# A change to a kernel

A Trainium2 kernel in raw Bass. Each change is traced through the code before it is run; then its result is given, and at the end why.

## The inputs

From the reference program:

~~~python
kernel_name = 'mk_lm_tower_d2_tok_ids1024_r4_09b19f'
~~~

The reference program's inputs, by name, type and shape:

~~~text
x: int32 [2, 1024]
L0_tok_W0: float32 [8000, 512]
L0_tok_W1: float32 [512, 256]
L0_attn_w_qkv: float32 [768, 256]
L0_attn_w_proj: float32 [256, 256]
L0_attn_b_proj: float32 [256]
L0_ffn_router_w: float32 [8, 256]
L0_ffn_router_b: float32 [8]
L0_ffn_gate_up_w: float32 [8, 512, 256]
L0_ffn_gate_up_b: float32 [8, 512]
L0_ffn_down_w: float32 [8, 256, 256]
L0_ffn_down_b: float32 [8, 256]
L1_attn_Wq: float32 [256, 256]
L1_attn_Wk: float32 [256, 256]
L1_attn_Wv: float32 [256, 256]
L1_attn_Wo: float32 [256, 256]
L1_ffn_w1: float32 [1024, 256]
L1_ffn_b1: float32 [1024]
L1_ffn_w2: float32 [256, 1024]
L1_ffn_b2: float32 [256]
~~~

## The kernel

This version passes the check below. Parts that the changes do not touch are left out, as marked.

~~~python
from contextlib import ExitStack
import concourse.bass as bass
from concourse import mybir
F32 = mybir.dt.float32
F32R = mybir.dt.float32r
BF16 = mybir.dt.bfloat16
I32 = mybir.dt.int32
U32 = mybir.dt.uint32
ALU = mybir.AluOpType
ACT = mybir.ActivationFunctionType
AX = mybir.AxisListType
P = 128
# ... lines 13 to 15 left out
def lm_tower(nc, ids, W0, w1_tok, wqkv0, wproj0, bproj0, router_w, router_b, expert_w, gate_up_b,
             down_b, wqkv1, wproj1, w1, b1, w2, b2, out):
    NT = ids.shape[1]
    VOCAB, KD = W0.shape
    D = out.shape[1]
    B = 2
    TB = NT // B
    T = TB * P
    KT = KD // P
    KC = D // P
# ... lines 26 to 28 left out
    NE = router_w.shape[2]
# ... lines 30 to 42 left out
    scratch = nc.dram_tensor("qk_parts", (2, 2, 3, B * D, T), BF16, kind="Internal").ap()
    with ExitStack() as ctx:
# ... lines 45 to 53 left out
        ps = ctx.enter_context(nc.psum_tensor("ps", [P, 8, 512], F32))
        h = sb("h", [P, NT, D])
        w1t_sb = sb("w1t_sb", [P, KT, D])
        wqkv_sb = [sb(f"wqkv_sb{n}", [P, KC, 3 * D]) for n in range(2)]
        wproj_sb = [sb(f"wproj_sb{n}", [P, KC, D]) for n in range(2)]
        bproj_sb = sb("bproj_sb", [P, D])
        rw_sb = sb("rw_sb", [P, KC, NE])
        rb_sb = sb("rb_sb", [P, NE])
        gub_sb = sb("gub_sb", [P, NE, 4])
        sgb_sb = sb("sgb_sb", [P, NE, 4])
        upb_sb = sb("upb_sb", [P, NE, 4])
        dnb_sb = sb("dnb_sb", [NE, D])
        w1T = [sb(f"w1T{n}", [P, KC, HC * P], F32R) for n in range(2)]
        w2T = [sb(f"w2T{n}", [P, HC, D], F32R) for n in range(2)]
        b1_sb = sb("b1_sb", [P, HC])
        b2_sb = sb("b2_sb", [P, D])
        ids_sb = sb("ids_sb", [P, NT], I32)
# ... lines 71 to 90 left out
        def embed_phase():
            with ExitStack() as scope:
                rows = sb("rows", [P, TB, KD], scope=scope)
                rowsT = sb("rowsT", [P, 2, KD], scope=scope)
                raw_w1 = sb("raw_w1", [P, HC, D], scope=scope)
                raw_w2 = sb("raw_w2", [P, KC, HC * P], scope=scope)
                sgn_w1 = sb("sgn_w1", [P, HC, D], scope=scope)
                sgn_w2 = sb("sgn_w2", [P, KC, HC * P], scope=scope)
                alpha = sb("alpha", [P, HC + KC], scope=scope)
                idf = sb("idf", [P, NT], scope=scope)
                idn = sb("idn", [P, NT], scope=scope)
                idc = sb("idc", [P, NT], U32, scope=scope)
                tok_scale = sb("tok_scale", [P, NT], scope=scope)
                block = scope.enter_context(nc.Block())
                @block.sync
                def _(sp):
# ... lines 107 to 111 left out
                    for dst, src in ((wqkv_sb[1], wqkv1), (wproj_sb[0], wproj0), (wproj_sb[1], wproj1),
                                     (rw_sb, router_w), (gub_sb, gate_up_b), (dnb_sb, down_b),
# ... lines 114 to 118 left out
                def _(pool):
# ... lines 120 to 132 left out
                    for b in range(B):
                        for t in range(TB):
                            pool.wait_ge(rows_T, 1 + b * (t + 1))
                            nc.gpsimd.indirect_dma_start(
                                rows[:, t, :], None, W0,
                                bass.IndirectOffsetOnAxis(ap=idc[:, b * TB + t:b * TB + t + 1], axis=0),
# ... lines 139 to 144 left out
                def _(dve):
# ... lines 146 to 149 left out
                    nc.vector.tensor_scalar(idn[:], idf[:], 0.0, float(VOCAB), ALU.is_lt,
                                            ALU.mult).then_inc(id_step, 1)
                    nc.vector.tensor_scalar(tok_scale[:], idf[:], 0.0, float(D) ** 0.5, ALU.not_equal,
                                            ALU.mult).then_inc(id_step, 1)
                    dve.wait_ge(id_step, 1 + 3)
                    nc.vector.tensor_tensor(idn[:], idn[:], idf[:], ALU.add).then_inc(id_step, 1)
# ... lines 156 to 159 left out
                    nc.vector.tensor_reduce(alpha[:, 0:HC], raw_w1[:], AX.X, ALU.add,
                                            apply_absolute_value=True).then_inc(alpha_step, 1)
                    nc.vector.tensor_reduce(alpha[:, HC:HC + KC], raw_w2[:], AX.X, ALU.add,
                                            apply_absolute_value=True).then_inc(alpha_step, 1)
                    dve.wait_ge(alpha_step, 1 + 2)
                    nc.vector.tensor_scalar(alpha[:, 0:HC], alpha[:, 0:HC], 1.0 / D, None,
                                            ALU.mult).then_inc(alpha_step, 1)
                    nc.vector.tensor_scalar(alpha[:, HC:HC + KC], alpha[:, HC:HC + KC], 1.0 / (HC * P), None,
                                            ALU.mult).then_inc(alpha_step, 1)
# ... lines 169 to 178 left out
                    for n, (sg, w, al) in enumerate(parts):
                        dve.wait_ge(sign_done, 1 + 2 + (1 if n < HC else 2))
                        nc.vector.scalar_tensor_tensor(sg, sg, al, w, ALU.mult, ALU.add).then_inc(eff_done, 1)
# ... lines 182 to 189 left out
                    nc.vector.tensor_scalar(sgb_sb[:], gub_sb[:], 1.702, None, ALU.mult)
                    nc.vector.tensor_scalar(upb_sb[:], gub_sb[:], 1.0, None, ALU.add)
                @block.tensor
                def _(pe):
                    pe.wait_ge(const_made, 1 + 9)
                    pe.wait_ge(w_in["tok"], 1 + 16)
                    with pe.Fori(0, B) as b:
                        for t in range(TB + 1):
# ... lines 198 to 204 left out
                            if t >= 1:
                                pe.wait_ge(rows_Tc, 1 + TB * b + t)
                                pe.wait_ge(h_ready, 1 + TB * b + max(t - 2, 0))
                                for k in range(KT):
                                    last = nc.tensor.matmul(ps[:, 2 + (t - 1) % 2, 0:D],
# ... lines 210 to 222 left out
                def _(act):
                    act.wait_ge(ids_ready, 1 + 1)
                    with act.Fori(0, B) as b:
                        for t in range(TB + 1):
# ... lines 227 to 231 left out
                            if t >= 1:
                                act.wait_ge(emb_done, 1 + TB * b + t)
                                plain(act)
                                nc.scalar.activation(h[:, b * TB + t - 1, :], ps[:, 2 + (t - 1) % 2, 0:D], ACT.Copy,
                                                     scale=tok_scale[:, bass.ds(b * TB + t - 1, 1)]).then_inc(h_ready, 1)
# ... lines 237 to 241 left out
        def ln_vector(dve, n, b, xn):
# ... lines 243 to 252 left out
            for t in range(TB):
                nc.vector.tensor_scalar(xn[:, t, :], h[:, b * TB + t, :], mv[:, t, 0:1], rsd[:, t:t + 1],
                                        ALU.subtract, ALU.mult).then_inc(xn_done, 1)
# ... lines 256 to 283 left out
        def qkv_phase(layer, v_all, stacks):
            with ExitStack() as scope:
                xn = sb(f"xn{layer}", [P, TB, D], scope=scope)
# ... lines 287 to 294 left out
                def _(dve):
                    for b in range(B):
                        ln_vector(dve, n0 + b, b, xn)
                    with dve.Fori(0, B) as b:
                        m = b + m0
                        for u in range(NF):
                            dve.wait_ge(qk_hi, 1 + NF * m + u + 1)
                            nc.vector.scalar_tensor_tensor(rest[:, u % 2, :], ps[:, 4 + u % 2, :], factor(u),
                                                           splits[:, u % 2, 0, :], ALU.mult,
# ... lines 304 to 310 left out
                def _(act):
# ... lines 312 to 320 left out
                    def v_out(b):
                        for t in range(TB):
                            act.wait_ge(v_ps, 1 + TB * (m0 + b) + t + 1)
                            nc.scalar.activation(v_all[:, t, b * D:(b + 1) * D], ps[:, 6 + t % 2, 0:D],
# ... lines 325 to 334 left out
                def _(pe):
                    def qk(b):
                        m = m0 + b
                        pe.wait_ge(xT_done, 1 + 4 * (n0 + b + 1))
                        for u in range(NF):
                            qk, f, c = u // 4, u // 2 % 2, u % 2
                            pe.wait_ge(qk_r, 1 + max(NF * m + u - 1, 0))
                            for k in range(KC):
                                last = nc.tensor.matmul(ps[:, 4 + u % 2, :],
                                                        wqkv_sb[layer][:, k, qk * D + f * P:qk * D + (f + 1) * P],
# ... lines 345 to 347 left out
                    def v(b):
                        for t in range(TB):
                            pe.wait_ge(v_done, 1 + max(TB * (m0 + b) + t - 1, 0))
                            for k in range(KC):
                                last = nc.tensor.matmul(ps[:, 6 + t % 2, 0:D], xT[:, b, k, t * P:(t + 1) * P],
                                                        wqkv_sb[layer][:, k, 2 * D:3 * D],
# ... lines 354 to 366 left out
                def _(sp):
                    for b in range(B):
                        m = m0 + b
                        for u in range(NF):
                            qk, f, c = u // 4, u // 2 % 2, u % 2
                            sp.wait_ge(qk_lo, 1 + NF * m + u + 1)
                            dst = scratch[layer, qk, :, b * D + f * P:b * D + (f + 1) * P, c * 512:(c + 1) * 512]
# ... lines 374 to 379 left out
                if layer == 0:
                    @block.gpsimd
                    def _(pool):
                        pool.wait_ge(w_in["rest"], 1 + 16 * 10)
                        with pool.Fori(0, B) as b:
                            pool.wait_ge(xn_done, 1 + TB * (b + 1))
                            for t in range(TB):
                                nc.gpsimd.tensor_tensor(h[:, b * TB + t, :], h[:, b * TB + t, :], bproj_sb[:],
                                                        ALU.add).then_inc(res_bias, 1)
# ... lines 389 to 392 left out
        def load_stack(sp, layer, it, i, stacks):
            for qk, parts in ((0, Q_PARTS), (1, K_PARTS)):
                for r, part in enumerate(parts):
                    src = scratch[layer, qk, part, bass.ds(it * CW, CW), :]
# ... lines 397 to 403 left out
        def copy_values(it, i, vg, v_all):
            nc.gpsimd.tensor_copy(vg[:, i, :, :, 0:HD], v_all[:, :, bass.ds(it * CW, CW)].rearrange(
# ... lines 406 to 452 left out
        def dve_norm(dve, layer, n, it, qc, bank, dsum, rden, attn):
            o = ps[:, bank, :].rearrange("p (i j c) -> p i j c", i=4, j=4)
            dve.wait_ge(o_ps, 1 + QC * n + qc + 1)
            nc.vector.tensor_scalar(dsum[:], o[:, :, :, HD], 1e-9 if layer == 0 else 0.0, None,
                                    ALU.add).then_inc(dsum_done, 1)
# ... lines 458 to 460 left out
            nc.vector.tensor_tensor(
                attn[:, qc * 4:qc * 4 + 4, bass.ds(it * CW, CW)].rearrange("p i (j d) -> p i j d", j=4), o[:, :, :, 0:HD],
                rden[:].rearrange("p i (j o) -> p i j o", o=1).to_broadcast((P, 4, 4, HD)),
                ALU.mult).then_inc(attn_done, 1)
        def turn(step, lag, after):
            return [qc for qc in range(QC) if step == OF_STRIP[LAST[qc]][-1] + lag + after]
        def reach(n):
            return 1 + (max(n, 0) if isinstance(n, int) else n)
        def values_used(n, u, size):
            if u >= size:
                return NS * n + UNITS[u - size][0] + 1
            return 0 if isinstance(n, int) and n == 0 else NS * (n - 1) + UNITS[u - size + NU][0] + 1
# ... lines 473 to 494 left out
        def softplus_attention(v_all, stacks, attn):
            LAG, NP = 7, 10
            TAIL = NP + 1
            with ExitStack() as scope:
# ... lines 499 to 516 left out
                def _(pe):
                    def step(it, rnd, i, s):
                        if s == 0:
                            pe.wait_ge(stack_in[0][i], 1 + 16 * 12 * (rnd + 1))
                        if s < NU:
                            pe.wait_ge(mx_done, reach(NU * it + s - 2))
# ... lines 523 to 552 left out
                def _(dve):
                    def step(it, rnd, i, s):
# ... lines 555 to 559 left out
                        if 0 <= v < NU:
# ... lines 561 to 565 left out
                            if SQ[v] == "dve":
                                dve.wait_ge(mx_done, 1 + NU * it + v + 1)
                                nc.vector.tensor_tensor(pr, pr, pr, ALU.mult).then_inc(sq_done["dve"], 1)
# ... lines 569 to 572 left out
                def _(pool):
# ... lines 574 to 576 left out
                    def step(it, rnd, i, s):
                        if s < NU and SQ[s] == "pool":
                            pr = filled(probs[:, s % NP], s)
                            pool.wait_ge(mx_done, 1 + NU * it + s + 1)
                            nc.gpsimd.tensor_tensor(pr, pr, pr, ALU.mult).then_inc(sq_done["pool"], 1)
                        if s == TAIL and not (isinstance(it, int) and it >= NG - 2):
# ... lines 583 to 586 left out
        def proj_phase(layer, attn):
            with ExitStack() as scope:
                attnT = sb(f"attnT{layer}", [P, 2, KC, 512], scope=scope)
                block = scope.enter_context(nc.Block())
                NQ = NT // 4
                @block.tensor
                def _(pe):
                    for n in range(NQ + 1):
                        if n < NQ:
                            for k in range(KC):
                                pe.wait_ge(at_done, 1 + KC * (NQ * layer + max(n - 1, 0)))
                                for i in range(4):
                                    b, t = n * 4 // TB, n * 4 % TB + i
                                    src = attn[:, t, b * D + k * P:b * D + (k + 1) * P]
                                    last = nc.tensor.transpose(ps[:, KC * (n % 2) + k, i * P:(i + 1) * P], src, ident[:])
                                last.then_inc(at_ps, 1)
                        if n >= 1:
                            pe.wait_ge(at_done, 1 + KC * (NQ * layer + n))
                            for i in range(4):
                                t = (n - 1) * 4 + i
                                pe.wait_ge(proj_done, 1 + NT * layer + max(t - 3, 0))
                                for k in range(KC):
                                    last = nc.tensor.matmul(ps[:, 4 + t % 4, 0:D],
# ... lines 610 to 613 left out
                def _(act):
                    for n in range(NQ):
                        for k in range(KC):
                            act.wait_ge(at_ps, 1 + KC * (NQ * layer + n) + k + 1)
                            act.wait_ge(proj_ps, 1 + NT * layer + 4 * max(n - 1, 0))
# ... lines 619 to 621 left out
                def _(dve):
                    for t in range(NT):
                        dve.wait_ge(proj_ps, 1 + NT * layer + t + 1)
                        nc.vector.tensor_tensor(h[:, t, :], h[:, t, :], ps[:, 4 + t % 4, 0:D],
                                                ALU.add).then_inc(proj_done, 1)
        rw_split, r_ps, r_step, top_done, cw_exp, cw_done, cwT_ps, cwT_done, db_ps, db_done = (
            sem(n) for n in ("rw_split", "r_ps", "r_step", "top_done", "cw_exp", "cw_done", "cwT_ps", "cwT_done",
                             "db_ps", "db_done"))
        gu_ps, sig_done, up_done, g_done, ga_done, a_done, ah_done, al_done, dn_ps, dn_done = (
            sem(n) for n in ("gu_ps", "sig_done", "up_done", "g_done", "ga_done", "a_done", "ah_done", "al_done",
                             "dn_ps", "dn_done"))
        rT_ps, rT_done = sem("rT_ps"), sem("rT_done")
        wh_done, wl_done = sem("wh_done"), sem("wl_done")
        ew_in = [sem("ew_in0"), sem("ew_in1")]
        NCH = NT // 4
        GUC = KC * 2 * KC * P
        WC = GUC + 2 * D
        def products(dst, lhs, rhs, n_k, stop=True):
            terms = [(k, a, b) for k in range(n_k) for a, b in ((0, 0), (1, 0), (0, 1))]
            for n, (k, a, b) in enumerate(terms):
                last = nc.tensor.matmul(dst, lhs(a, k), rhs(b, k), start=(n == 0), stop=(n == len(terms) - 1))
            return last
        def over_experts(eng, hidden, down, split):
            def expert(e, rnd, par, last):
                for c in range(NCH):
                    if c < NCH - 1:
                        hidden(e, par, c + 1)
                    elif not last:
                        hidden(e + 1, 1 - par, 0)
                    if c == 1 and not last:
                        split(e + 1, rnd + par, 1 - par)
                    down(e, par, c)
            with eng.Fori(0, NE // 2 - 1) as rnd:
                for par in range(2):
                    expert(2 * rnd + par, rnd, par, False)
            expert(NE - 2, NE // 2 - 1, 0, False)
            expert(NE - 1, NE // 2 - 1, 1, True)
        def nothing(*_):
            pass
        def experts_phase():
            with ExitStack() as scope:
                xn = sb("ffn_xn", [P, TB, D], scope=scope)
                x_hl = [sb(f"ffn_x{n}", [P, KC, NT * P], F32R, scope=scope) for n in range(2)]
                rw_hl = [sb(f"rw{n}", [P, KC, NE], F32R, scope=scope) for n in range(2)]
                raw = sb("expert_raw", [P, 2, WC], scope=scope)
                w_hl = [sb(f"expert_w{n}", [P, 2, WC], F32R, scope=scope) for n in range(2)]
                a_hl = [sb(f"expert_a{n}", [P, 2, 2, 512], F32R, scope=scope) for n in range(2)]
                a_sb = sb("expert_a", [P, 2, 512], scope=scope)
                sig = sb("sig", [P, 2, 512], scope=scope)
                upc = sb("upc", [P, 2, 512], scope=scope)
                gc = sb("gc", [P, 2, 512], scope=scope)
                rs = sb("rs", [P, NT, NE], scope=scope)
                top_v = sb("top_v", [P, NT, NE], scope=scope)
                top_i = sb("top_i", [P, NT, NE], U32, scope=scope)
                top_f = sb("top_f", [P, NT, NE], scope=scope)
                gap = sb("gap", [P, 4, NT], scope=scope)
                pick = sb("pick", [P, NT, NE], scope=scope)
                cw = sb("cw", [P, NT, NE], scope=scope)
                cwT = sb("cwT", [NE, NCH, 512], scope=scope)
                rT = sb("rT", [NE, NCH, 512], scope=scope)
                block = scope.enter_context(nc.Block())
                LN_BANKS = ((0, 1, 2, 3), (4, 5, 6, 7))
                guw = [w[:, :, 0:GUC].rearrange("p s (k f) -> p s k f", k=KC) for w in w_hl]
                dnw = [w[:, :, GUC:WC].rearrange("p s (k d) -> p s k d", k=2) for w in w_hl]
                def rows_bc(ap):
                    return ap.rearrange("p (t o) -> p t o", o=1).to_broadcast((P, NT, NE))
                @block.sync
                def _(sp):
                    for e in range(2):
                        sp.dma_start(raw[:, e, :], expert_w[e, :, :]).then_inc(ew_in[e], 16)
                    with sp.Fori(0, NE // 2 - 1) as rnd:
                        for par in range(2):
                            sp.wait_ge(wl_done, 1 + 2 * rnd + par + 1)
                            sp.dma_start(raw[:, par, :], expert_w[2 * rnd + par + 2, :, :]).then_inc(ew_in[par], 16)
                @block.gpsimd
                def _(pool):
                    def split(e, rnd, par):
                        pool.wait_ge(wh_done, 1 + e + 1)
                        nc.gpsimd.tensor_tensor(w_hl[1][:, par, :], raw[:, par, :],
                                                w_hl[0][:, par, :].bitcast(F32), ALU.subtract).then_inc(wl_done, 1)
                    def hidden(e, par, c):
                        for hc in range(2):
                            pool.wait_ge(ah_done, 1 + 2 * (NCH * e + c) + hc + 1)
                            nc.gpsimd.tensor_tensor(a_hl[1][:, c % 2, hc, :], a_sb[:, hc, :],
                                                    a_hl[0][:, c % 2, hc, :].bitcast(F32),
# ... lines 707 to 712 stand in the diff
                    for b in range(B):
                        ln_vector(dve, B + b, b, xn)
                        ln_low_parts(dve, B + b, x_hl, b, LN_BANKS[b])
# ... lines 716 to 721 stand in the diff
                    dve.wait_ge(r_ps, 1 + NCH)
                    step(nc.vector.tensor_tensor(
                        rs[:], ps[:, 7, 0:NT * NE].rearrange("p (t e) -> p t e", e=NE),
                        rb_sb[:].rearrange("p (o e) -> p o e", o=1).to_broadcast((P, NT, NE)), ALU.add), 1)
                    for t in range(NT):
                        nc.vector.max(top_v[:, t, :], rs[:, t, :]).then_inc(r_step, 1)
                    dve.wait_ge(r_step, 1 + 1 + NT)
                    nc.vector.tensor_tensor(gap[:, 0, :], top_v[:, :, 1], top_v[:, :, 0],
                                            ALU.subtract).then_inc(top_done, 1)
                    for t in range(NT):
                        nc.vector.max_index(top_i[:, t, :], top_v[:, t, :], rs[:, t, :]).then_inc(r_step, 1)
                    dve.wait_ge(r_step, 1 + 1 + 2 * NT)
                    k = 1 + 2 * NT
                    step(nc.vector.tensor_copy(top_f[:], top_i[:]), k + 1)
                    dve.wait_ge(cw_exp, 1 + 1)
                    step(nc.vector.tensor_scalar(gap[:, 2, :], gap[:, 1, :], 1.0, None, ALU.add), k + 2)
                    step(nc.vector.reciprocal(gap[:, 2, :], gap[:, 2, :]), k + 3)
                    step(nc.vector.tensor_tensor(gap[:, 3, :], gap[:, 1, :], gap[:, 2, :], ALU.mult), k + 4)
                    numbers = expert_no[:].rearrange("p (o e) -> p o e", o=1).to_broadcast((P, NT, NE))
                    step(nc.vector.tensor_tensor(cw[:], numbers, rows_bc(top_f[:, :, 0]), ALU.is_equal), k + 5)
                    step(nc.vector.tensor_tensor(pick[:], numbers, rows_bc(top_f[:, :, 1]), ALU.is_equal), k + 6)
# ... lines 743 to 779 stand in the diff
                    def split(e, rnd, par):
                        act.wait_ge(ew_in[par], 1 + 16 * (rnd + 1))
                        if not isinstance(e, int) or e > 0:
                            act.wait_ge(dn_ps, 1 + 4 * NCH * (e - 1))
                        nc.scalar.activation(w_hl[0][:, par, :], raw[:, par, :], ACT.Copy).then_inc(wh_done, 1)
                    def hidden(e, par, c):
                        for hc in range(2):
                            w = 2 * (NCH * e + c) + hc
                            act.wait_ge(gu_ps, 1 + w + 1)
                            act.wait_ge(ga_done, reach(w - 1))
                            plain(act)
                            nc.scalar.activation(sig[:, hc, :], ps[:, 2 * hc, :], ACT.Sigmoid,
                                                 bias=sgb_sb[:, e, hc:hc + 1], scale=1.702).then_inc(sig_done, 1)
                            act.wait_ge(a_done, 1 + w + 1)
                            act.wait_ge(dn_ps, reach(4 * (NCH * e + c - 1)))
                            nc.scalar.activation(a_hl[0][:, c % 2, hc, :], a_sb[:, hc, :],
                                                 ACT.Copy).then_inc(ah_done, 1)
# ... lines 797 to 806 stand in the diff
                    act.wait_ge(top_done, 1 + 1)
                    nc.scalar.activation(gap[:, 1, :], gap[:, 0, :], ACT.Exp).then_inc(cw_exp, 1)
# ... lines 809 to 815 stand in the diff
                    def hidden(e, par, c):
                        if c == 0:
                            pe.wait_ge(wh_done, 1 + e + 1)
                            pe.wait_ge(wl_done, 1 + e + 1)
                        for hc in range(2):
                            pe.wait_ge(g_done, reach(2 * (NCH * e + c) + hc - 1))
                            for gu in range(2):
                                f = gu * 2 * P + hc * P
                                last = products(ps[:, 2 * hc + gu, :], lambda x, k: guw[x][:, par, k, f:f + P],
                                                lambda x, k: x_hl[x][:, k, c * 512:(c + 1) * 512], KC)
                            last.then_inc(gu_ps, 1)
                    def down(e, par, c):
                        pe.wait_ge(al_done, 1 + 2 * (NCH * e + c) + 2)
                        for t in range(4):
                            pe.wait_ge(dn_done, 1 + 4 * (NCH * e + c) + t + 1)
                            products(ps[:, 4 + t, 0:D], lambda x, k: a_hl[x][:, c % 2, k, t * P:(t + 1) * P],
                                     lambda x, k: dnw[x][:, par, k, :], 2).then_inc(dn_ps, 1)
                    ln_tensor(pe, B, xn, LN_BANKS[0])
                    pe.wait_ge(xlo_done, 1 + 4)
                    hidden(0, 0, 0)
                    ln_tensor(pe, B + 1, xn, LN_BANKS[1])
                    pe.wait_ge(xlo_done, 1 + 8)
                    pe.wait_ge(rw_split, 1 + 2)
                    for n in range(NCH + 1):
                        if n < NCH:
                            pe.wait_ge(rT_done, 1 + max(n - 2, 0))
                            products(ps[0:NE, 4 + n % 3, :], lambda x, k: rw_hl[x][:, k, :],
                                     lambda x, k: x_hl[x][:, k, n * 512:(n + 1) * 512], KC).then_inc(rT_ps, 1)
                        if n >= 1:
                            pe.wait_ge(rT_done, 1 + n)
                            for t in range(4 * n - 4, 4 * n):
                                last = nc.tensor.transpose(ps[:, 7, t * NE:(t + 1) * NE],
                                                           rT[:, n - 1, t % 4 * P:(t % 4 + 1) * P], ident[0:NE, 0:NE])
                            last.then_inc(r_ps, 1)
                    pe.wait_ge(cw_done, 1 + 1)
                    for n in range(NCH):
                        for t in range(4):
                            last = nc.tensor.transpose(ps[0:NE, 4 + n, t * P:(t + 1) * P], cw[:, 4 * n + t, :], ident[:])
                        last.then_inc(cwT_ps, 1)
                    for w in range(NT // 2):
                        pe.wait_ge(cwT_done, 1 + (NCH if w < 4 else w // 2 + 1))
                        pe.wait_ge(db_done, 1 + max(w - 3, 0))
                        for t in range(2):
                            last = nc.tensor.matmul(ps[:, 4 + w % 4, t * D:(t + 1) * D],
                                                    cwT[:, w // 2, (2 * (w % 2) + t) * P:(2 * (w % 2) + t + 1) * P],
                                                    dnb_sb[:], start=True, stop=True)
                        last.then_inc(db_ps, 1)
                    pe.wait_ge(db_done, 1 + NT // 2)
                    pe.sem_inc(dn_done, 4)
                    over_experts(pe, hidden, down, nothing)
        MAXES = [(j, t, k0, min(512, (t + 1) * P - k0)) for n in range(TB // 2) for j in range(4)
                 for t in (n, TB - 1 - n) for k0 in range(0, (t + 1) * P, 512)]
        NM = len(MAXES)
        M_END = 14
        def maxes_after(u):
            return range(NM * min(u, M_END) // M_END, NM * min(u + 1, M_END) // M_END)
        am_ps, am_done, am_all, mT_ps, m_step, m_out = (
            sem(n) for n in ("am_ps", "am_done", "am_all", "mT_ps", "m_step", "m_out"))
        sb_ps, p_done, ones_done = sem("sb_ps"), sem("p_done"), sem("ones_done")
        def softmax_attention(v_all, stacks, attn):
            LAG, NP = 8, 10
            MAX_BANKS = (4, 5, 7)
            TAIL = NP + 1
            with ExitStack() as scope:
                probs = sb("probs", [P, NP, 2, 512], scope=scope)
                vg = sb("vg1", [P, 3, TB, 4, 32], scope=scope)
                oT = sb("oT1", [P, 512], scope=scope)
                dsum = sb("dsum1", [P, 4, 4], scope=scope)
                rden = sb("rden1", [P, 4, 4], scope=scope)
                mx1 = sb("mx1", [P, 4, TB], scope=scope)
                mx2 = sb("mx2", [P, 4, TB], scope=scope)
                m_rest = sb("m_rest", [4 * TB, P], scope=scope)
                m_parts = sb("m_parts", [4 * TB, 3, P], BF16, scope=scope)
                block = scope.enter_context(nc.Block())
                def last(it):
                    return isinstance(it, int) and it == NG - 1
                @block.sync
                def _(sp):
                    def send_maxima(n, i):
                        sp.wait_ge(m_step, 1 + 4 * (n + 1))
# ... lines 896 to 908 left out
                def _(pe):
                    def maxes(n, i, units):
                        for w in units:
                            j, t, k0, keys = MAXES[w]
                            diag = k0 + keys == (t + 1) * P
                            if w == 0 and not (isinstance(n, int) and n == 0):
                                pe.wait_ge(m_step, 1 + 4 * (n - 1) + 2)
                            pe.wait_ge(am_done, reach(NM * n + w - 2))
# ... lines 917 to 930 left out
                    def step(it, rnd, i, s):
# ... lines 932 to 936 left out
                        if s < NU:
                            pe.wait_ge(p_done, reach(NU * it + s - 1))
# ... lines 939 to 966 left out
                def _(dve):
# ... lines 968 to 979 left out
                    def parts(n):
# ... lines 981 to 983 left out
                        nc.vector.tensor_scalar(m_parts[:, 0, :], src, -1.0, None, ALU.mult).then_inc(m_step, 1)
                        dve.wait_ge(m_step, 1 + 4 * n + 1)
                        nc.vector.scalar_tensor_tensor(m_rest[:], src, -1.0, m_parts[:, 0, :], ALU.mult,
# ... lines 987 to 1017 left out
        def mlp_phase():
            with ExitStack() as scope:
                xn = sb("mlp_xn", [P, TB, D], scope=scope)
                x_hl = [sb(f"mlp_x{n}", [P, KC, NT * P], F32R, scope=scope) for n in range(2)]
# ... lines 1022 to 1027 left out
                def _(dve):
                    def hidden(c):
                        for f in range(HC):
                            dve.wait_ge(hid_hi, 1 + c * HC + f + 1)
                            nc.vector.tensor_tensor(hT[1][:, c % 2, f, :], hid[:, f % 4, :],
                                                    hT[0][:, c % 2, f, :].bitcast(F32), ALU.subtract).then_inc(hid_lo, 1)
                    def output(c):
                        dve.wait_ge(b2_done, 1 + NT)
                        for t in range(4):
                            w = 4 * c + t
                            dve.wait_ge(mo_ps, 1 + w + 1)
                            nc.vector.tensor_tensor(h[:, w, :], h[:, w, :], ps[:, 6 + t % 2, 0:D],
                                                    ALU.add).then_inc(mo_done, 1)
# ... lines 1041 to 1043 left out
                    hidden(0)
                    ln_low_parts(dve, n0 + 1, x_hl, 1, LN_BANKS[1])
                    for c in range(NCH):
                        if c < NCH - 1:
                            hidden(c + 1)
                        output(c)
                @block.gpsimd
                def _(pool):
                    with pool.Fori(0, B) as b:
                        pool.wait_ge(xn_done, 1 + TB * (b + n0 + 1))
                        for t in range(TB):
                            nc.gpsimd.tensor_tensor(h[:, b * TB + t, :], h[:, b * TB + t, :], b2_sb[:],
                                                    ALU.add).then_inc(b2_done, 1)
                @block.scalar
                def _(act):
                    def hidden(c):
                        for f in range(HC):
                            w = c * HC + f
                            act.wait_ge(hid_ps, 1 + w + 1)
                            act.wait_ge(hid_lo, reach(w - 3))
                            nc.scalar.activation(hid[:, f % 4, :], ps[:, HB_[f % 4], :],
                                                 ACT.Gelu, bias=b1_sb[:, f:f + 1]).then_inc(hid_f, 1)
                            act.wait_ge(hid_f, 1 + w + 1)
                            act.wait_ge(mo_ps, reach(4 * (c - 1)))
                            nc.scalar.activation(hT[0][:, c % 2, f, :], hid[:, f % 4, :], ACT.Copy).then_inc(hid_hi, 1)
# ... lines 1069 to 1074 left out
                    hidden(0)
                    transposed(1)
                    for c in range(1, NCH):
                        hidden(c)
                @block.tensor
                def _(pe):
                    def hidden(c):
                        for f in range(HC):
                            pe.wait_ge(hid_f, reach(c * HC + f - 3))
                            products(ps[:, HB_[f % 4], :], lambda x, k: w1T[x][:, k, f * P:(f + 1) * P],
                                     lambda x, k: x_hl[x][:, k, c * 512:(c + 1) * 512], KC).then_inc(hid_ps, 1)
                    def output(c):
                        pe.wait_ge(hid_lo, 1 + (c + 1) * HC)
                        for t in range(4):
                            pe.wait_ge(mo_done, reach(4 * c + t - 1))
                            products(ps[:, 6 + t % 2, 0:D], lambda x, f: hT[x][:, c % 2, f, t * P:(t + 1) * P],
# ... lines 1091 to 1093 left out
                    hidden(0)
                    ln_tensor(pe, n0 + 1, xn, LN_BANKS[1])
                    for c in range(NCH):
                        if c < NCH - 1:
                            if c == 0:
                                pe.wait_ge(xlo_done, 1 + 4 * (B + 2))
                            hidden(c + 1)
                        output(c)
                @block.sync
                def _(sp):
                    with sp.Fori(0, NT) as w:
                        sp.wait_ge(mo_done, 1 + w + 1)
                        sp.dma_start(out[bass.ds(w * P, P), :], h[:, w, :]).then_inc(stored, 16)
                    sp.wait_ge(stored, 1 + 16 * NT)
# ... lines 1108 to 1129 left out
        for layer in range(2):
            with ExitStack() as scope:
                v_all = attn = sb(f"v_attn{layer}", [P, TB, B * D], scope=scope)
# ... lines 1133 to 1143 left out
def kernel(**inputs):
# ... lines 1145 to 1148 left out
    D = 256
# ... lines 1150 to 1156 left out
    dn = a["L0_ffn_down_w"].transpose(0, 2, 1).reshape(8, 2, P, D).transpose(0, 2, 1, 3).reshape(8, P, 512)
# ... lines 1158 to 1182 left out
    out = nc.dram_tensor("out", (tokens, D), F32, kind="ExternalOutput").ap()
    lm_tower(nc, *args, out)
    r = run_bass_kernel_spmd(nc, [{f"in_{k}": v for k, v in arrays.items()}], core_ids=[0])
    return r.results[0]["out"].reshape(*a["x"].shape, D)
~~~

## The check

Each version is built for the chip and then run in the instruction-level simulator with its race detector on. The run must end, and the outputs must be finite and agree with the reference within bounds. A version can fail by a data race, a semaphore race, a deadlock, NaN or inf, wrong values, a read of memory that it has not written, or a refusal by the build. The simulator fills memory that was never written with NaN and refuses most reads of bytes that still belong to an earlier tile.

## Change 1, to the kernel above

~~~diff
--- before.py
+++ after.py
@@ -707,6 +707,11 @@
                                                     ALU.subtract).then_inc(al_done, 1)
                     split(0, 0, 0)
                     hidden(0, 0, 0)
+                    for w in range(NT // 2):
+                        pool.wait_ge(db_ps, 1 + w + 1)
+                        nc.gpsimd.tensor_tensor(h[:, 2 * w:2 * w + 2, :], h[:, 2 * w:2 * w + 2, :],
+                                                ps[:, 4 + w % 4, :].rearrange("p (t d) -> p t d", t=2),
+                                                ALU.add).then_inc(db_done, 1)
                     over_experts(pool, hidden, nothing, split)
                 @block.vector
                 def _(dve):
@@ -716,6 +721,32 @@
                     dve.wait_ge(rw_split, 1 + 1)
                     nc.vector.tensor_tensor(rw_hl[1][:], rw_sb[:], rw_hl[0][:].bitcast(F32),
                                             ALU.subtract).then_inc(rw_split, 1)
+                    def hidden(e, par, c):
+                        for hc in range(2):
+                            w = 2 * (NCH * e + c) + hc
+                            dve.wait_ge(gu_ps, 1 + w + 1)
+                            nc.vector.tensor_scalar(upc[:, hc, :], ps[:, 2 * hc + 1, :], upb_sb[:, e, 2 + hc:3 + hc],
+                                                    -6.0, ALU.add, ALU.max).then_inc(up_done, 1)
+                            dve.wait_ge(sig_done, 1 + w + 1)
+                            nc.vector.tensor_scalar(gc[:, hc, :], ps[:, 2 * hc, :], gub_sb[:, e, hc:hc + 1],
+                                                    -7.0, ALU.add, ALU.max).then_inc(g_done, 1)
+                            dve.wait_ge(g_done, 1 + w + 1)
+                            nc.vector.scalar_tensor_tensor(gc[:, hc, :], gc[:, hc, :], 7.0, sig[:, hc, :],
+                                                           ALU.min, ALU.mult).then_inc(ga_done, 1)
+                            dve.wait_ge(ga_done, 1 + w + 1)
+                            dve.wait_ge(up_done, 1 + w + 1)
+                            dve.wait_ge(al_done, reach(w - 1))
+                            nc.vector.scalar_tensor_tensor(a_sb[:, hc, :], upc[:, hc, :], 8.0, gc[:, hc, :],
+                                                           ALU.min, ALU.mult).then_inc(a_done, 1)
+                    def down(e, par, c):
+                        for t in range(4):
+                            tile = 4 * c + t
+                            dve.wait_ge(dn_ps, 1 + 4 * (NCH * e + c) + t + 1)
+                            nc.vector.scalar_tensor_tensor(h[:, tile, :], ps[:, 4 + t, 0:D],
+                                                           cw[:, tile, e:e + 1] if isinstance(e, int) else
+                                                           cw[:, tile, bass.ds(e, 1)],
+                                                           h[:, tile, :], ALU.mult, ALU.add).then_inc(dn_done, 1)
+                    hidden(0, 0, 0)
                     def step(ins, k):
                         ins.then_inc(r_step, 1)
                         dve.wait_ge(r_step, 1 + k)
@@ -743,37 +774,6 @@
                     step(nc.vector.tensor_tensor(cw[:], cw[:], rows_bc(gap[:, 2, :]), ALU.mult), k + 7)
                     step(nc.vector.tensor_tensor(pick[:], pick[:], rows_bc(gap[:, 3, :]), ALU.mult), k + 8)
                     nc.vector.tensor_tensor(cw[:], cw[:], pick[:], ALU.add).then_inc(cw_done, 1)
-                    def hidden(e, par, c):
-                        for hc in range(2):
-                            w = 2 * (NCH * e + c) + hc
-                            dve.wait_ge(gu_ps, 1 + w + 1)
-                            nc.vector.tensor_scalar(upc[:, hc, :], ps[:, 2 * hc + 1, :], upb_sb[:, e, 2 + hc:3 + hc],
-                                                    -6.0, ALU.add, ALU.max).then_inc(up_done, 1)
-                            dve.wait_ge(sig_done, 1 + w + 1)
-                            nc.vector.tensor_scalar(gc[:, hc, :], ps[:, 2 * hc, :], gub_sb[:, e, hc:hc + 1],
-                                                    -7.0, ALU.add, ALU.max).then_inc(g_done, 1)
-                            dve.wait_ge(g_done, 1 + w + 1)
-                            nc.vector.scalar_tensor_tensor(gc[:, hc, :], gc[:, hc, :], 7.0, sig[:, hc, :],
-                                                           ALU.min, ALU.mult).then_inc(ga_done, 1)
-                            dve.wait_ge(ga_done, 1 + w + 1)
-                            dve.wait_ge(up_done, 1 + w + 1)
-                            dve.wait_ge(al_done, reach(w - 1))
-                            nc.vector.scalar_tensor_tensor(a_sb[:, hc, :], upc[:, hc, :], 8.0, gc[:, hc, :],
-                                                           ALU.min, ALU.mult).then_inc(a_done, 1)
-                    def down(e, par, c):
-                        for t in range(4):
-                            tile = 4 * c + t
-                            dve.wait_ge(dn_ps, 1 + 4 * (NCH * e + c) + t + 1)
-                            nc.vector.scalar_tensor_tensor(h[:, tile, :], ps[:, 4 + t, 0:D],
-                                                           cw[:, tile, e:e + 1] if isinstance(e, int) else
-                                                           cw[:, tile, bass.ds(e, 1)],
-                                                           h[:, tile, :], ALU.mult, ALU.add).then_inc(dn_done, 1)
-                    hidden(0, 0, 0)
-                    for w in range(NT // 2):
-                        dve.wait_ge(db_ps, 1 + w + 1)
-                        nc.vector.tensor_tensor(h[:, 2 * w:2 * w + 2, :], h[:, 2 * w:2 * w + 2, :],
-                                                ps[:, 4 + w % 4, :].rearrange("p (t d) -> p t d", t=2),
-                                                ALU.add).then_inc(db_done, 1)
                     over_experts(dve, hidden, down, nothing)
                 @block.scalar
                 def _(act):
@@ -797,10 +797,11 @@
                     nc.scalar.activation(rw_hl[0][:], rw_sb[:], ACT.Copy).then_inc(rw_split, 1)
                     for b in range(B):
                         ln_deviation(act, B + b)
-                        if b == 1:
-                            split(0, 0, 0)
                         ln_scalar(act, B + b, lambda k, c: x_hl[0][:, k, b * T + c * 512:b * T + (c + 1) * 512],
                                   LN_BANKS[b])
+                        if b == 0:
+                            split(0, 0, 0)
+                    hidden(0, 0, 0)
                     for n in range(NCH):
                         act.wait_ge(rT_ps, 1 + n + 1)
                         nc.scalar.activation(rT[:, n, :], ps[0:NE, 4 + n % 3, :], ACT.Copy).then_inc(rT_done, 1)
@@ -809,7 +810,6 @@
                     for n in range(NCH):
                         act.wait_ge(cwT_ps, 1 + n + 1)
                         nc.scalar.activation(cwT[:, n, :], ps[0:NE, 4 + n, :], ACT.Copy).then_inc(cwT_done, 1)
-                    hidden(0, 0, 0)
                     over_experts(act, hidden, nothing, split)
                 @block.tensor
                 def _(pe):
~~~

### Trace

1. The hunks in order.
 - Pool block: adds a loop of NT // 2 trips after `hidden(0, 0, 0)`. Each trip waits on `db_ps`, adds `ps[:, 4 + w % 4, :]` into `h[:, 2 * w:2 * w + 2, :]` with `nc.gpsimd.tensor_tensor`, and increments `db_done`.
 - Vector block, upper: `hidden` and `down` are defined before `step`, and `hidden(0, 0, 0)` now runs before the router chain.
 - Vector block, lower: the old definitions, the old `hidden(0, 0, 0)` and the old `db_done` loop are removed.
 - Scalar block: `split(0, 0, 0)` moves from before `ln_scalar` of b == 1 to after `ln_scalar` of b == 0. `hidden(0, 0, 0)` moves ahead of the `rT_ps` loop, from its old place before `over_experts`.

2. Pool loop operands. `ps` is declared `ps = ctx.enter_context(nc.psum_tensor("ps", [P, 8, 512], F32))`, so it lives in PSUM. The added call is `nc.gpsimd.tensor_tensor(h[...], h[...], ps[:, 4 + w % 4, :].rearrange("p (t d) -> p t d", t=2), ALU.add)`, with out and in0 in SBUF and in1 in PSUM. At w = 0 in1 is bank 4, at w = 3 bank 7, and at the last trip again one of banks 4 to 7. The rearrange changes only the view. Is a PSUM operand legal on this engine? The PSUM page of the Trainium skill states that GpSimd has no PSUM read or write port, and that a GpSimd op with a PSUM operand fails the verifier of the compiler back end. No line copies the bank to SBUF first, so the operand reaches the instruction as PSUM on every trip. This is met when the instruction is built or verified, before any simulated cycle.

3. Other Pool instructions, for contrast. `split` uses `w_hl` and `raw`; `hidden` uses `a_hl` and `a_sb`; the `proj` bias and `b2_sb` adds use `h` and SBUF tensors. All are declared by `sb(...)`. The added loop is the only printed gpsimd compute with `ps` as an operand.

4. Vector `hidden(0, 0, 0)` placed early: does it deadlock? Its first waits are `gu_ps` at 2 for hc = 0 and 3 for hc = 1. Tensor issues its own `hidden(0, 0, 0)` after `ln_tensor(pe, B, ...)` and `xlo_done` at 5, gated by `wh_done` and `wl_done` at 2. Vector runs both `ln_vector` and `ln_low_parts` turns before its `hidden`, so the low parts that Tensor needs come earlier. `g_done` for hc = 0 and 1 is `reach(-1)` and `reach(0)`, both 1, so Tensor does not wait on Vector there. No cycle shows.

5. Scalar order. `split(0, 0, 0)` waits `ew_in[0]` at 17, from the sync load of expert 0; for e = 0 the `dn_ps` wait is skipped. It raises `wh_done` to 2, then Pool raises `wl_done` to 2. Tensor needs these before `ln_tensor(pe, B + 1, ...)`, and Scalar's b == 1 turn needs that `ln_tensor`. The split after b == 0 precedes the b == 1 turn, so this closes. Then `hidden(0, 0, 0)` on Scalar waits `gu_ps` and, after its sigmoid, `a_done` at 2 and 3. Vector supplies these from its early `hidden`, whose `sig_done` wait Scalar meets first. Its `al_done` wait is `reach(w - 1)`, which is 1 for both trips.

6. Banks of the early hidden. Hidden uses banks 0 to 3 (`2 * hc + gu`), while `LN_BANKS[1]` is 4 to 7 and the router uses `4 + n % 3` and 7. The sets are disjoint. `LN_BANKS[0]` is 0 to 3, and Tensor waits `xlo_done` at 5 before writing there.

7. The bias loop as a dependence. Pool runs `hidden(0, 0, 0)`, waiting `ah_done` at 2 and 3, which Scalar now gives before the router. Tensor's `pe.wait_ge(db_done, 1 + max(w - 3, 0))` and the final `1 + NT // 2` count the Pool increments as they counted Vector's. Vector's `down` writes `h` only after `dn_ps`, which Tensor raises after `db_done` is full and `dn_done` is bumped. The counts therefore agree, and the writes of `h` remain ordered through Tensor.

8. Early `upb_sb` and `sgb_sb` use. Both are written in `embed_phase`, an earlier block. The moved reads keep their names and indices, with e = 0.

9. Weighing. The reordering on Vector and Scalar closes at each wait examined. The Pool read of `ps` is certain on every schedule and comes at the build, ahead of anything the simulator could meet. The forecast is that the build refuses the kernel on the PSUM operand of `nc.gpsimd.tensor_tensor` in the new loop.

Verdict before the run: the build refuses it (chance of passing: 3 in 100).

### Result

The version was refused by the build.

~~~text
ValueError: I-4506 (InstTensorTensor): ins[1], tensor 'ps', is in PSUM, which the Pool engine (nc.gpsimd) cannot read or write, and the compiler refuses it. Issue this instruction on nc.vector or nc.scalar, or give it a tensor in SBUF
  line 1184, in kernel: lm_tower(nc, *args, out)
  line 1141, in lm_tower: experts_phase()
  line 696, in experts_phase: @block.gpsimd
  line 712, in _: nc.gpsimd.tensor_tensor(h[:, 2 * w:2 * w + 2, :], h[:, 2 * w:2 * w + 2, :],
~~~

## Trying a fix

Step 2 found this. `ins[1], tensor 'ps'` is in1 of the `nc.gpsimd.tensor_tensor` at line 712, bank `4 + w % 4`. A repair can issue the `db_done` loop on an engine that reads PSUM. Vector can also have `cw_done` raised before waiting on `db_ps`.

~~~diff
--- before.py
+++ after.py
@@ -708,9 +708,4 @@
                     split(0, 0, 0)
                     hidden(0, 0, 0)
-                    for w in range(NT // 2):
-                        pool.wait_ge(db_ps, 1 + w + 1)
-                        nc.gpsimd.tensor_tensor(h[:, 2 * w:2 * w + 2, :], h[:, 2 * w:2 * w + 2, :],
-                                                ps[:, 4 + w % 4, :].rearrange("p (t d) -> p t d", t=2),
-                                                ALU.add).then_inc(db_done, 1)
                     over_experts(pool, hidden, nothing, split)
                 @block.vector
@@ -775,4 +770,9 @@
                     step(nc.vector.tensor_tensor(pick[:], pick[:], rows_bc(gap[:, 3, :]), ALU.mult), k + 8)
                     nc.vector.tensor_tensor(cw[:], cw[:], pick[:], ALU.add).then_inc(cw_done, 1)
+                    for w in range(NT // 2):
+                        dve.wait_ge(db_ps, 1 + w + 1)
+                        nc.vector.tensor_tensor(h[:, 2 * w:2 * w + 2, :], h[:, 2 * w:2 * w + 2, :],
+                                                ps[:, 4 + w % 4, :].rearrange("p (t d) -> p t d", t=2),
+                                                ALU.add).then_inc(db_done, 1)
                     over_experts(dve, hidden, down, nothing)
                 @block.scalar
~~~

Vector may read banks 4 to 7, and the loop keeps its `db_ps` waits and its NT // 2 increments of `db_done`. It follows the `cw_done` increment that Tensor needs before raising `db_ps`, so no cycle forms. The early `hidden(0, 0, 0)` stays on Vector and Scalar and uses banks 0 to 3. The remaining risk is an ordering fault of that early work, in the left-out layer-norm helpers, which the build refusal hid; this looks small. Chance of passing: 92 in 100.

The patched version passed the check.

The run confirms that the refusal is gone and that the early `hidden(0, 0, 0)` and moved `split(0, 0, 0)` pass together with the loop on Vector; the patched version was not run on a chip. The patch cures the fault, at the price of one part of the change: the bias add is no longer on Pool. A Scalar copy into SBUF before a Pool add is another place to mend, untested here.

## Why change 1 failed

The deciding rule is that Pool can neither read nor write PSUM. The build's message and the PSUM page of the Trainium skill both state it. A rearrange alters the view and not the memory, so it gives no way round the rule. Before the change the same add stood on `nc.vector`, which can read PSUM and here takes only one tensor input from it.

On a chip. The build refuses this version, so no program exists and nothing reaches a chip.

The trace in hindsight. The forecast was right. Step 2 decided it: it traced `ps` to its PSUM declaration, saw that no line copies the bank to SBUF, and applied the engine rule. Step 3 rightly set the added loop apart from the other printed Pool compute.

Steps 4 to 6 rest partly on the left-out bodies of `ln_tensor`, `ln_scalar`, `ln_deviation` and `ln_low_parts`, which the trace did not mark. The patched version keeps the early `hidden(0, 0, 0)` on Vector and Scalar and the moved `split(0, 0, 0)`, so the check settles those doubts for that version. Step 7's ordering with the loop on Pool was not run.

To carry over. When a change puts an instruction on `nc.gpsimd`, follow every operand, inputs and output alike, back through slices and rearranges to its declaration: if one is a PSUM tensor, the build refuses the instruction, however well its semaphore counts agree.
